# Graph attention layer, then eight expert feed-forward blocks, over 2048 nodes

A Trainium2 kernel in raw Bass, and a series of changes to it. Each change is traced through the code, then its result is given.

The kernel is written engine by engine inside one block, and every order between engines comes from named semaphores with computed counts. A first loop over 16 row tiles normalises `x`, transposes it, and multiplies it into per-head features and scores, while the adjacency rows are transposed into a mask. A second loop over 8 head pairs builds split fp16 weights in `w_att`, compares scores into `g_f8`, masks them on the vector engine and accumulates the matmuls in eight PSUM banks. A third loop over 8 experts applies projections, two layer normalisations and a feed-forward network, with weight chunks double buffered in `w_stage`. Buffers such as `w_prod`, `ps_tr`, `g_f8` and the PSUM banks are reused, and counts such as `w_ready`, `tr_free`, `g_free` and `seq_evac` say when a reuse is allowed.

## The inputs

The reference program's inputs, by name, type and shape:

~~~text
x: float32 [2048, 512]
adj: float32 [2048, 2048]
L0_gnn_W_seq: float32 [512, 512]
L0_gnn_a1: float32 [32]
L0_gnn_a2: float32 [32]
L0_gnn_W_out: float32 [512, 512]
L0_gnn_b_out: float32 [512]
L0_ffn_ln_g: float32 [512]
L0_ffn_ln_b: float32 [512]
L0_ffn_attn_w: float32 [512, 512]
L0_ffn_attn_b: float32 [512]
L0_ffn_gate_w: float32 [512, 8]
L0_ffn_w1: float32 [8, 512, 2048]
L0_ffn_b1: float32 [8, 2048]
L0_ffn_w2: float32 [8, 2048, 512]
L0_ffn_b2: float32 [8, 512]
L0_ffn_next_w: float32 [512, 512]
L0_ffn_next_b: float32 [512]
~~~

## The kernel

This version passes the check below. Parts that the changes do not touch are left out, as marked.

~~~python
from contextlib import ExitStack
import concourse.bass as bass
from concourse import mybir
F32 = mybir.dt.float32
F16 = mybir.dt.float16
BF16 = mybir.dt.bfloat16
F8 = mybir.dt.float8e4
U8 = mybir.dt.uint8
U32 = mybir.dt.uint32
ALU = mybir.AluOpType
ACT = mybir.ActivationFunctionType
AX = mybir.AxisListType
P = 128
N = 2048
D = 512
H = 16
DH = D // H
V1 = DH + 1
T = N // P
K = D // P
E = 8
F = 2048
FT = F // P
HALF = N // 2
PAIRS = H // 2
VEC = E * K + 2 * K
EPS = 1e-5
WS = 2.0 ** 10
XS = 2.0 ** 8
HS = 2.0 ** 6
KAPPA = 2.0 ** 10
BIG = 2.0 ** 100
NEG1 = 184.0
POS1 = 56.0
DVE_CMP = {(0, 1), (1, 1), (2, 1)}
def gat_moe_kernel(nc, x, adj, w_seq, a1, a2, w_out, b_out, ln_g, ln_b, attn_w, attn_b, w1, b1,
                   w2, b2, next_w, next_b, out):
    ctx = ExitStack()
    with ctx:
        def sb(name, shape, dt):
            return ctx.enter_context(nc.sbuf_tensor(name, shape, dt))
        def sem(name):
            return ctx.enter_context(nc.semaphore(name))
        def view(region, start, dt, *dims):
            size = {F32: 4, F16: 2, BF16: 2, F8: 1, U8: 1, U32: 4}[dt]
            n = size
            for d in dims:
                n *= d
            ap = region[:, start:start + n].bitcast(dt)
            names = [f"d{i}" for i in range(len(dims))]
            if len(dims) > 1:
                ap = ap.rearrange(f"p ({' '.join(names)}) -> p {' '.join(names)}",
                                  **dict(zip(names[1:], dims[1:])))
            return ap
# ... lines 55 to 139 left out
        s1T_dram = nc.dram_tensor("s1T_dram", (H, N), F32, kind="Internal").ap()
        ps = ctx.enter_context(nc.psum_tensor("ps", [P, 8, 512], F32))
# ... lines 142 to 159 left out
        xn_ready, xT_done, xhi_done, xlo_done = sem("xn_ready"), sem("xT_done"), sem("xhi_done"), sem("xlo_done")
        s_done, seq_done, s_evac, seq_evac = sem("s_done"), sem("seq_done"), sem("s_evac"), sem("seq_evac")
        adj_cast, lonely_done, adj_bin = sem("adj_cast"), sem("lonely_done"), sem("adj_bin")
        adjT_a, adjT_b, mask_dve, mask_act = sem("adjT_a"), sem("adjT_b"), sem("mask_dve"), sem("mask_act")
# ... lines 164 to 166 left out
        s1_row_in = [sem(f"s1_row_in{b}") for b in range(2)]
        thr_ready, w_prod_step, w_ready = sem("thr_ready"), sem("w_prod_step"), sem("w_ready")
        act_cmp, dve_cmp, g_ready, g_free = sem("act_cmp"), sem("dve_cmp"), sem("g_ready"), sem("g_free")
        acc_done, lo_copied, acc_free = sem("acc_done"), sem("lo_copied"), sem("acc_free")
        acc_scaled, num_done = sem("acc_scaled"), sem("num_done")
        rows_in = sem("rows_in")
        w_in = [sem(f"w_in{s}") for s in range(2)]
        whi_done, wlo_done = sem("whi_done"), sem("wlo_done")
        rden_done, hid_ready, x_res_in = sem("rden_done"), sem("hid_ready"), sem("x_res_in")
        tr_done, tr_hi, tr_free = sem("tr_done"), sem("tr_hi"), sem("tr_free")
        mo_done, mo_free, ma_done, ma_free = sem("mo_done"), sem("mo_free"), sem("ma_done"), sem("ma_free")
        nx_done, nx_free = sem("nx_done"), sem("nx_free")
        neg_ready, en_ready, elu_step = sem("neg_ready"), sem("en_ready"), sem("elu_step")
        norm_step, norm_sqrt, xh_ready = sem("norm_step"), sem("norm_sqrt"), sem("xh_ready")
        xl_hi_done, xl_lo_done, xa_ready = sem("xl_hi_done"), sem("xl_lo_done"), sem("xa_ready")
        h_done, h_gelu, hhi_done, hlo_done = sem("h_done"), sem("h_gelu"), sem("hhi_done"), sem("hlo_done")
        y_done, y_free, yhi_done, ylo_done = sem("y_done"), sem("y_free"), sem("yhi_done"), sem("ylo_done")
        og_ready, out_ready, out_stored = sem("og_ready"), sem("out_ready"), sem("out_stored")
        def settle(eng):
            eng.nop(nofuse=True)
        block = ctx.enter_context(nc.Block())
        @block.sync
        def _(sp):
            for i in range(4):
                if i == 1:
                    sp.dma_start(wseq_f, w_seq.rearrange("(k p) n -> p k n", p=P)).then_inc(wseq_in, 16)
                    sp.dma_start(a_row[:, 0, :], a1.partition_broadcast(P)).then_inc(a_in, 16)
                    sp.dma_start(a_row[:, 1, :], a2.partition_broadcast(P)).then_inc(a_in, 16)
                sp.dma_start(x_all[:, 4 * i:4 * i + 4, :], x_t[:, 4 * i:4 * i + 4, :]).then_inc(x_in[i], 16)
            for u in range(2):
                sp.dma_start(adj_f[u], adj_t[:, u, :]).then_inc(adj_in[u], 16)
            with sp.Fori(1, T // 2) as i:
                for u in range(2):
                    sp.wait_ge(adj_cast, 2 * i + u - 1)
                    sp.dma_start(adj_f[u], adj_t[:, 2 * i + u, :]).then_inc(adj_in[u], 16)
            def load_s1_row(q, b):
                sp.dma_start(s1_row[b], s1T_dram[bass.ds(2 * q, 2), b * HALF:(b + 1) * HALF]
                             .partition_broadcast(P)).then_inc(s1_row_in[b], 16)
            sp.wait_ge(s1T_out, 16)
            sp.wait_ge(wother_step, 9)
            for b in range(2):
                load_s1_row(0, b)
            with sp.Fori(1, PAIRS) as q:
                for b in range(2):
                    sp.wait_ge(act_cmp, 16 * q + 8 * b - 8)
                    sp.wait_ge(dve_cmp, 16 * q + 8 * b - 8)
                    load_s1_row(q, b)
            sp.wait_ge(act_cmp, 16 * PAIRS)
            sp.wait_ge(dve_cmp, 16 * PAIRS)
            def load_chunk(e, c, first=False):
                if not first:
                    sp.wait_ge(wlo_done, 8 * e + c - 1)
                src = w1_c[:, e, c] if c < 4 else w2_c[:, e, c - 4]
                sp.dma_start(w_stage[c % 2], src).then_inc(w_in[c % 2], 16)
            for c in range(8):
                load_chunk(0, c, first=(c < 2))
                if c == 1:
                    sp.wait_ge(num_done, 4 * PAIRS)
                    for row, src in ((bout_row, b_out), (battn_row, attn_b), (bnext_row, next_b)):
                        sp.dma_start(row, src.partition_broadcast(P)).then_inc(rows_in, 16)
                    sp.dma_start(x_res, x_e[:, :, 0, :]).then_inc(x_res_in, 16)
            with sp.Fori(1, E) as e:
                for c in range(8):
                    load_chunk(e, c)
                    if c == 0:
                        sp.wait_ge(xl_lo_done, e)
                        sp.dma_start(x_res, x_e[:, :, e, :]).then_inc(x_res_in, 16)
        @block.gpsimd
        def _(pool):
            pool.memset(ident[:, :], 0.0).then_inc(ident_made, 1)
            pool.memset(ident_b[:, :], 0.0).then_inc(ident_made, 1)
            pool.wait_ge(ident_made, 2)
            for m in (ident, ident_b):
                pool.affine_select(out=m[:, :], in_=m[:, :], compare_op=ALU.not_equal, fill=1.0, base=0,
                                   pattern=[[-1, P]], channel_multiplier=1).then_inc(ident_made, 1)
            pool.dma_start(b1_rows, b1.rearrange("e (f p) -> (e f) p", p=P)).then_inc(cols_in, 16)
            pool.dma_start(vec_rows[0:E * K], b2.rearrange("e (k p) -> (e k) p", p=P)).then_inc(cols_in, 16)
            pool.dma_start(vec_rows[E * K:E * K + K], ln_g.rearrange("(k p) -> k p", p=P)).then_inc(cols_in, 16)
            pool.dma_start(vec_rows[E * K + K:VEC], ln_b.rearrange("(k p) -> k p", p=P)).then_inc(cols_in, 16)
            for i, w in enumerate((w_out, attn_w, next_w)):
                hi, lo = fixed[i]
                flat_hi, flat_lo = (a.rearrange("p k n -> p (k n)") for a in (hi, lo))
                if i:
                    pool.wait_ge(wother_step, 3 * i)
                pool.dma_start(wother_f.rearrange("p (k n) -> p k n", k=K),
                               w.rearrange("(k p) n -> p k n", p=P)).then_inc(wother_in, 16)
                pool.wait_ge(wother_in, 16 * (i + 1))
                pool.tensor_scalar(wother_f, wother_f, WS, 1.0, ALU.mult, ALU.mult).then_inc(wother_step, 1)
                pool.wait_ge(wother_step, 3 * i + 1)
                pool.tensor_copy(flat_hi, wother_f).then_inc(wother_step, 1)
                pool.wait_ge(wother_step, 3 * i + 2)
                pool.tensor_tensor(flat_lo, wother_f, flat_hi, ALU.subtract).then_inc(wother_step, 1)
            pool.wait_ge(sT_evac, T)
            pool.dma_start(s1T_dram, s1T[0:H, :]).then_inc(s1T_out, 16)
            pool.wait_ge(smax_done, 1)
            pool.partition_all_reduce(smax_all[:, :], smax[:, :], P, bass.bass_isa.ReduceOp.max)\
                .then_inc(smax_all_done, 1)
            with pool.Fori(0, E) as e:
                pool.wait_ge(out_ready, e + 1)
                pool.dma_start(out_e[:, :, e, :], y_rows).then_inc(out_stored, 16)
            pool.wait_ge(out_stored, 16 * E)
        @block.tensor
        def _(pe):
            def three(outp, a_hi, a_lo, b_hi, b_lo, start, stop, **kw):
                pe.matmul(outp, a_hi, b_hi, start=start, stop=False, **kw)
                pe.matmul(outp, a_hi, b_lo, start=False, stop=False, **kw)
                return pe.matmul(outp, a_lo, b_hi, start=False, stop=stop, **kw)
            pe.wait_ge(ident_made, 4)
            pe.wait_ge(cols_in, 64)
            pe.transpose(ps[:, 7, 0:P], b1_rows, ident[:, :])
            pe.transpose(ps[:, 7, P:P + VEC], vec_rows[0:VEC], ident[0:VEC, 0:VEC]).then_inc(cols_turned, 1)
            def lead(t, u, first=False):
                pe.wait_ge(xn_ready, t + 1)
                if not first:
                    pe.wait_ge(xlo_done, t - 1)
                for k in range(K):
                    last = pe.transpose(ps[:, u, k * P:(k + 1) * P], xn0[u][:, k * P:(k + 1) * P], ident[:, :])
                last.then_inc(xT_done, 1)
            def lag(t, u, first=False):
                pe.wait_ge(xlo_done, t + 1)
                if not first:
                    pe.wait_ge(s_evac, t)
                else:
                    pe.wait_ge(wseq_lo_done, 1)
                    pe.wait_ge(wa_step, 6)
                    pe.wait_ge(cols_evac, 3)
                for k in range(K):
                    last = three(ps[:, 4, 0:2 * H], xnT_hi[u][:, k], xnT_lo[u][:, k], wa_hi[:, k], wa_lo[:, k],
                                 k == 0, k == K - 1)
                last.then_inc(s_done, 1)
                if not first:
                    pe.wait_ge(seq_evac, t - 1)
                for k in range(K):
                    last = three(ps[:, 2 + u, :], xnT_hi[u][:, k], xnT_lo[u][:, k], wseq_hi[:, k], wseq_lo[:, k],
                                 k == 0, k == K - 1)
                last.then_inc(seq_done, 1)
                pe.wait_ge(adj_bin, t + 1)
                for half, (read, done) in enumerate(((mask_dve, adjT_a), (mask_act, adjT_b))):
                    if not first:
                        pe.wait_ge(read, t)
                    for j in range(8):
                        jj = 8 * half + j
                        last = pe.transpose(ps_adjT[half][:, j, :], adj_b[u][:, jj * P:(jj + 1) * P], ident_b[:, :])
                    last.then_inc(done, 1)
                pe.wait_ge(s_evac, t + 1)
                if not first:
                    pe.wait_ge(sT_evac, t)
                pe.transpose(ps[0:H, 5, 0:P], s1_now[u][:, :], ident[:, :]).then_inc(sT_done, 1)
            lead(0, 0, first=True)
            lead(1, 1, first=True)
            lag(0, 0, first=True)
            with pe.Fori(0, T // 2 - 1) as i:
                lead(2 * i + 2, 0)
                lag(2 * i + 1, 1)
                lead(2 * i + 3, 1)
                lag(2 * i + 2, 0)
            lag(T - 1, 1)
            def pair(q, wb, first=False):
                w = w_att[wb]
                pe.wait_ge(w_ready, 2 * q + 2)
                for b in range(2):
                    for g in range(2):
                        group = 4 * q + 2 * b + g
                        if not (first and b == 0):
                            pe.wait_ge(acc_free, group - 1)
                        else:
                            pe.wait_ge(mask_act, T)
                            pe.wait_ge(mask_dve, T)
                            pe.wait_ge(coef_step, 9)
                        for c in range(T // 2):
                            if g == 0:
                                pe.wait_ge(g_ready, 16 * q + 8 * b + c + 1)
                            if g == 0 or c == 0:
                                settle(pe)
                            for j in (2 * c, 2 * c + 1):
                                for a in range(4):
                                    acc = ps[:, 4 * g + a, 0:8 * V1]
                                    cols = slice((4 * g + a) * P, (4 * g + a + 1) * P)
                                    for hh in range(2):
                                        last_g = pe.matmul(acc[:, hh * 4 * V1:(hh + 1) * 4 * V1],
                                                           g_f8[b][:, j, hh, cols], w[:, j, hh, :],
                                                           start=(j == 0 and hh == 0), stop=False,
                                                           skip_group_check=True)
                                    rows = slice(b * HALF + (4 * g + a) * P, b * HALF + (4 * g + a + 1) * P)
                                    last_m = pe.matmul(acc.rearrange("p (x k c) -> p x k c", k=2, c=V1)[:, :, 1, :],
                                                       mask_f8[:, j, rows],
                                                       w[:, j].rearrange("p h (x k c) -> p (h x) k c", k=2, c=V1)[:, :, 1, :],
                                                       start=False, stop=(j == T - 1), skip_group_check=True)
                            if g == 1:
                                last_g.then_inc(g_free, 1)
                        last_m.then_inc(acc_done, 1)
            pair(0, 0, first=True)
            pair(1, 1)
            with pe.Fori(0, PAIRS // 2 - 1) as i:
                pair(2 * i + 2, 0)
                pair(2 * i + 3, 1)
            def transpose_rows(src, n, ready, count):
                pe.wait_ge(ready, count)
                pe.wait_ge(tr_free, n)
                for k in range(K):
                    for u in range(2):
                        last = pe.transpose(ps_tr[:, k, u * P:(u + 1) * P], src[:, u, k * P:(k + 1) * P], ident[:, :])
                last.then_inc(tr_done, 1)
            def project(a_hi, a_lo, b_hi, b_lo, done):
                for u in range(2):
                    for k in range(K):
                        rows = slice(u * P, (u + 1) * P)
                        last = three(ps_mm[:, u, :], a_hi[:, k, rows], a_lo[:, k, rows], b_hi[:, k], b_lo[:, k],
                                     k == 0, k == K - 1)
                last.then_inc(done, 1)
            def w1_tiles(e, fp, first=False):
                c = fp // 2
                if fp % 2 == 0:
                    pe.wait_ge(wlo_done, 8 * e + c + 1)
                if fp == 0:
                    pe.wait_ge(tr_free, 3 * e + 3)
                if not (first and fp < 2):
                    pe.wait_ge(h_gelu, 8 * e + fp - 1)
                for f in range(2):
# ... lines 386 to 390 left out
            def w2_chunk(e, c):
# ... lines 392 to 402 left out
                last.then_inc(y_done, 1)
            def step(e, ffn=True, ahead=True, first=False):
                n = e + 1
                if ahead:
# ... lines 407 to 410 left out
                if ahead:
                    pe.wait_ge(tr_free, 3 * n + 1)
                    if ffn and not first:
                        pe.wait_ge(nx_free, e)
# ... lines 415 to 446 left out
        def _(act):
            act.wait_ge(wseq_in, 16)
            act.activation(wseq_hi, wseq_f, ACT.Copy, scale=WS).then_inc(wseq_hi_done, 1)
            act.wait_ge(ln_step, 3)
            act.activation(ln_s[:, :], ln_v[:, :], ACT.Sqrt).then_inc(sqrt_done, 1)
            def cast(t, u, count, first=False):
                act.wait_ge(adj_in[u], 16 * count)
                if not first:
                    act.wait_ge(adjT_b, t - 1)
                act.activation(adj_b[u], adj_f[u], ACT.Copy, accum_out=rowsum[:, u:u + 1]).then_inc(adj_cast, 1)
            def lead(t, u, first=False):
                act.wait_ge(xT_done, t + 1)
                if not first:
                    act.wait_ge(seq_done, t - 1)
                act.activation(xnT_hi[u].rearrange("p k c -> p (k c)"), ps[:, u, :], ACT.Copy, scale=XS)\
                    .then_inc(xhi_done, 1)
            def lag(t):
                act.wait_ge(adjT_b, t + 1)
                act.activation(mask_u8[:, 8:16, bass.ds(t * P, P)], ps_adjT[1], ACT.Copy, scale=NEG1)\
                    .then_inc(mask_act, 1)
                act.wait_ge(sT_done, t + 1)
                act.activation(s1T[0:H, bass.ds(t * P, P)], ps[0:H, 5, 0:P], ACT.Copy).then_inc(sT_evac, 1)
            cast(0, 0, 1, first=True)
            cast(1, 1, 1, first=True)
            lead(0, 0, first=True)
            lead(1, 1, first=True)
            lag(0)
            with act.Fori(0, T // 2 - 1) as i:
# ... lines 475 to 487 left out
            def copy_low(q, b, g):
                group = 4 * q + 2 * b + g
                act.wait_ge(acc_done, group + 1)
                act.activation(acc_lo[g], ps[:, 4 * g:4 * g + 4, 0:8 * V1]
                               .rearrange("p a (h x c) -> p a h x c", h=2, x=2)[:, :, :, 1, :], ACT.Copy)\
                    .then_inc(lo_copied, 1)
            def compare_unit(q, b, tb, evac, free):
                act.wait_ge(s1_row_in[b], 16 * (q + 1))
                for c in range(T // 2):
                    if evac and c in (0, 4):
                        copy_low(q - 1, b, c // 4)
                    if free:
                        act.wait_ge(g_free, 16 * (q - 1) + 8 * b + c + 1)
                    if free or c == 0:
                        settle(act)
                    for j in (2 * c, 2 * c + 1):
                        for hh in range(2):
                            if (j % 4, hh) not in DVE_CMP:
                                last = act.activation(g_f8[b][:, j, hh, :], s1_row[b][:, hh, :], ACT.Sigmoid,
                                                      bias=thr_now[tb][:, 1, j, hh:hh + 1], scale=BIG,
                                                      saturate=False)
                    last.then_inc(act_cmp, 1)
            def pair(q, tb, evac=True):
                act.wait_ge(thr_ready, q + 1)
                for b in range(2):
                    compare_unit(q, b, tb, evac, evac)
            act.wait_ge(adjT_b, T)
            pair(0, 0, evac=False)
            pair(1, 1)
            with act.Fori(0, PAIRS // 2 - 1) as i:
                pair(2 * i + 2, 0)
                pair(2 * i + 3, 1)
            for b in range(2):
                for g in range(2):
                    copy_low(PAIRS - 1, b, g)
            def split_chunk(e, c, first=False):
                act.wait_ge(w_in[c % 2], 16 * (4 * e + c // 2 + 1))
                if not first:
                    if c < 4:
                        act.wait_ge(h_done, 8 * (e - 1) + 2 * c + 2)
                    else:
                        act.wait_ge(y_done, 4 * (e - 1) + c - 3)
                act.activation(wpart_hi[c], w_stage[c % 2], ACT.Copy, scale=WS).then_inc(whi_done, 1)
            def transposed_hi(dst, n):
                act.wait_ge(tr_done, n + 1)
                act.activation(dst, ps_tr, ACT.Copy, scale=XS).then_inc(tr_hi, 1)
            def gelu(e, fp, first=False):
                act.wait_ge(h_done, 8 * e + fp + 1)
                if not (first and fp < 2):
                    act.wait_ge(hlo_done, 8 * e + fp - 1)
                for f in range(2):
                    bias = b1_col[:, bass.ds(e, 1), 2 * fp + f:2 * fp + f + 1].rearrange("p a b -> p (a b)")
                    last = act.activation(h_f[fp % 2][:, f, :], ps_h[fp % 2][:, f, :], ACT.Gelu,
                                          bias=bias, scale=1.0 / (WS * XS))
                last.then_inc(h_gelu, 1)
            def norm_root(n):
                act.wait_ge(norm_step, n)
                act.activation(ln_s[:, 0:2], ln_v[:, 0:2], ACT.Sqrt).then_inc(norm_sqrt, 1)
            def step(e, ffn=True, ahead=True, first=False):
                n = e + 1
                if ahead:
# ... lines 549 to 568 left out
                if ahead:
                    split_chunk(n, 2, not ffn)
                    act.wait_ge(tr_free, 3 * n + 2)
                    act.activation(xlT_hi, xl, ACT.Copy, scale=XS).then_inc(xl_hi_done, 1)
                if ffn:
                    gelu(e, 6)
# ... lines 575 to 592 left out
        def _(dve):
            def inverse_std(v, s, t, r, step, at, root, root_at):
                dve.wait_ge(root, root_at)
                dve.reciprocal(t, s).then_inc(step, 1)
                dve.wait_ge(step, at + 1)
                dve.tensor_tensor(t, t, v, ALU.mult).then_inc(step, 1)
                dve.wait_ge(step, at + 2)
                dve.tensor_tensor(t, t, s, ALU.add).then_inc(step, 1)
                dve.wait_ge(step, at + 3)
                dve.reciprocal(r, t).then_inc(step, 1)
                dve.wait_ge(step, at + 4)
# ... lines 604 to 614 left out
            dve.wait_ge(wseq_hi_done, 1)
            dve.scalar_tensor_tensor(wseq_lo, wseq_f, WS, wseq_hi, ALU.mult, ALU.subtract).then_inc(wseq_lo_done, 1)
            dve.wait_ge(a_in, 32)
            for i in range(2):
# ... lines 619 to 624 left out
            wa_flat, wah_flat, wal_flat = (wa_f.rearrange("p k i h -> p (k i h)"),
                                           wa_hi.rearrange("p k c -> p (k c)"), wa_lo.rearrange("p k c -> p (k c)"))
            dve.tensor_scalar(wah_flat, wa_flat, WS, None, ALU.mult).then_inc(wa_step, 1)
            dve.wait_ge(wa_step, 5)
            dve.scalar_tensor_tensor(wal_flat, wa_flat, WS, wah_flat, ALU.mult, ALU.subtract).then_inc(wa_step, 1)
            dve.memset(seqv[:, :, DH::V1], 1.0)
            dve.wait_ge(cols_turned, 1)
            dve.tensor_copy(b1_col[:, :, :].rearrange("p e f -> p (e f)"), ps[:, 7, 0:P]).then_inc(cols_evac, 1)
            dve.tensor_scalar(vec_col[:, 0:E * K], ps[:, 7, P:P + E * K], HS, None, ALU.mult).then_inc(cols_evac, 1)
            dve.tensor_copy(vec_col[:, E * K:VEC], ps[:, 7, P + E * K:P + VEC]).then_inc(cols_evac, 1)
            dve.wait_ge(ln_step, 3)
            inverse_std(ln_v[:, :], ln_s[:, :], ln_t[:, :], ln_r[:, :], ln_step, 3, sqrt_done, 1)
            def lead_xn(t, u, first=False):
                if not first:
                    dve.wait_ge(xT_done, t - 1)
                mean = mv[:, bass.ds(t, 1), 0:1].rearrange("p a b -> p (a b)")
                dve.tensor_scalar(xn0[u], x_all[:, bass.ds(t, 1), :].rearrange("p t d -> p (t d)"), mean,
                                  ln_r[:, bass.ds(t, 1)], ALU.subtract, ALU.mult).then_inc(xn_ready, 1)
            def lead_adj(t, u):
                dve.wait_ge(adj_cast, t + 1)
                dve.tensor_scalar(lonely[:, u:u + 1], rowsum[:, u:u + 1], 0.5, None, ALU.is_lt).then_inc(lonely_done, 1)
                dve.wait_ge(lonely_done, t + 1)
                dve.tensor_scalar(adj_b[u], adj_b[u], lonely[:, u:u + 1], None, ALU.max).then_inc(adj_bin, 1)
            def lead_lo(t, u):
                dve.wait_ge(xhi_done, t + 1)
                dve.scalar_tensor_tensor(xnT_lo[u].rearrange("p k c -> p (k c)"), ps[:, u, :], XS,
                                         xnT_hi[u].rearrange("p k c -> p (k c)"), ALU.mult, ALU.subtract)\
                    .then_inc(xlo_done, 1)
            def lag_mask(t):
                dve.wait_ge(adjT_a, t + 1)
                dve.tensor_scalar(mask_u8[:, 0:8, bass.ds(t * P, P)], ps_adjT[0], NEG1, None, ALU.mult)\
                    .then_inc(mask_dve, 1)
            def lag_seq(t, u):
                dve.wait_ge(s_done, t + 1)
                dve.tensor_scalar(s1_now[u][:, :], ps[:, 4, 0:H], 1.0 / (WS * XS), None, ALU.mult)
                dve.tensor_scalar(s12[:, bass.ds(t, 1), :].rearrange("p t h -> p (t h)"), ps[:, 4, 0:2 * H],
                                  1.0 / (WS * XS), None, ALU.mult).then_inc(s_evac, 1)
                dve.wait_ge(seq_done, t + 1)
                dve.tensor_scalar(seqv[:, bass.ds(t, 1), :].rearrange("p t (h c) -> p (t h) c", c=V1)[:, :, 0:DH],
                                  ps[:, 2 + u, :].rearrange("p (h c) -> p h c", c=DH),
                                  1.0 / (WS * XS), None, ALU.mult).then_inc(seq_evac, 1)
            lead_xn(0, 0, first=True)
            lead_xn(1, 1, first=True)
            lead_adj(0, 0)
            lead_adj(1, 1)
            lead_lo(0, 0)
            lead_lo(1, 1)
# ... lines 672 to 686 left out
            for kind, factor in ((0, -1.0), (1, BIG)):
                dve.tensor_scalar(thr[:, :, kind].rearrange("p q t h -> p t q h"), by_pair, factor, None, ALU.mult)\
                    .then_inc(coef_step, 1)
            dve.wait_ge(smax_all_done, 1)
            top = smax_all[:, :].unsqueeze(1).to_broadcast([P, T, H])
            dve.tensor_tensor(su, s2, top, ALU.subtract).then_inc(coef_step, 1)
            dve.tensor_tensor(st_a, s1, top, ALU.add).then_inc(coef_step, 1)
            dve.wait_ge(coef_step, 4)
# ... lines 695 to 697 left out
            dve.wait_ge(exp_done, 2)
            dve.tensor_scalar(e_b, e_b, KAPPA, None, ALU.mult).then_inc(coef_step, 1)
            dve.tensor_scalar(e_d, e_d, -KAPPA, None, ALU.mult).then_inc(coef_step, 1)
            dve.wait_ge(seq_evac, T)
            dve.wait_ge(coef_step, 8)
            dve.wait_ge(exp_done, 4)
            dve.tensor_copy(rden[:, :, :], s12[:, 0:2, 0:H]).then_inc(coef_step, 1)
            def make_w(q, wb):
                dve.tensor_copy(thr_now[wb][:, :, :, :].rearrange("p k t h -> p (k t h)"),
                                thr[:, bass.ds(q, 1)].rearrange("p q k t h -> p (q k t h)")).then_inc(thr_ready, 1)
                for jb in range(2):
                    js = slice(8 * jb, 8 * jb + 8)
                    dve.wait_ge(w_ready, 2 * q + jb)
                    v = seqv[:, js, bass.ds(2 * q * V1, 2 * V1)].rearrange("p t (h c) -> p t h c", c=V1)
                    for kind, coef in ((0, e_b), (1, e_d)):
                        f = coef[:, js, bass.ds(2 * q, 2)].unsqueeze(3).to_broadcast([P, 8, 2, V1])
                        dve.tensor_tensor(w_prod[:, :, :, kind * V1:(kind + 1) * V1], v, f, ALU.mult)\
                            .then_inc(w_prod_step, 1)
                    dve.wait_ge(w_prod_step, 6 * q + 3 * jb + 2)
                    hi, lo = w_att[wb][:, js, :, 0:2 * V1], w_att[wb][:, js, :, 2 * V1:4 * V1]
                    dve.tensor_copy(hi, w_prod).then_inc(w_prod_step, 1)
                    dve.wait_ge(w_prod_step, 6 * q + 3 * jb + 3)
                    dve.tensor_tensor(lo, w_prod, hi, ALU.subtract).then_inc(w_ready, 1)
            def acc_add(q, b, g):
                group = 4 * q + 2 * b + g
                dve.wait_ge(lo_copied, group + 1)
                dve.tensor_tensor(acc_s[g], ps[:, 4 * g:4 * g + 4, 0:8 * V1]
                                  .rearrange("p a (h x c) -> p a h x c", h=2, x=2)[:, :, :, 0, :],
                                  acc_lo[g], ALU.add).then_inc(acc_free, 1)
            def acc_scale(q, b, g):
                group = 4 * q + 2 * b + g
                dve.wait_ge(acc_free, group + 1)
                s = acc_s[g].rearrange("p a h (k c) -> p a (h k) c", c=V1)
                t0 = 8 * b + 4 * g
                coef = a_c[:, t0:t0 + 4].rearrange("p t h k -> p t (h k)")[:, :, bass.ds(4 * q, 4)]
                dve.tensor_tensor(s, s, coef.unsqueeze(3).to_broadcast([P, 4, 4, V1]), ALU.mult)\
                    .then_inc(acc_scaled, 1)
            def acc_sum(q, b, g):
                group = 4 * q + 2 * b + g
                dve.wait_ge(acc_scaled, group + 1)
                t0 = 8 * b + 4 * g
                dst = seqv[:, t0:t0 + 4, bass.ds(2 * q * V1, 2 * V1)].rearrange("p t (h c) -> p t h c", c=V1)
                dve.tensor_tensor(dst, acc_s[g][:, :, :, 0:V1], acc_s[g][:, :, :, V1:2 * V1], ALU.add)\
                    .then_inc(num_done, 1)
            def mask_chunk(q, b, c):
                dve.wait_ge(act_cmp, 16 * q + 8 * b + c + 1)
                dve.wait_ge(dve_cmp, 16 * q + 8 * b + c + 1)
                g = g_u32[b][:, 2 * c:2 * c + 2]
                m = mask_u32[:, 2 * c:2 * c + 2, b * HALF // 4:(b + 1) * HALF // 4]
                dve.tensor_tensor(g, g, m.unsqueeze(2).to_broadcast([P, 2, 2, HALF // 4]), ALU.bitwise_and)\
                    .then_inc(g_ready, 1)
            def unit(q, b, tb, evac):
# ... lines 750 to 763 left out
                mask_chunk(q, b, T // 2 - 1)
            def pair(q, wb, evac=True):
                make_w(q, wb)
                for b in range(2):
                    unit(q, b, wb, evac)
            dve.wait_ge(mask_act, T)
            dve.wait_ge(mask_dve, T)
            pair(0, 0, evac=False)
            pair(1, 1)
            with dve.Fori(0, PAIRS // 2 - 1) as i:
# ... lines 774 to 781 left out
            def tiles(e, n=H * V1):
                return rows[:, :, bass.ds(e, 1), 0:n].rearrange("p u t c -> p u (t c)")
            def split_chunk(n, c):
                dve.wait_ge(whi_done, 8 * n + c + 1)
                dve.scalar_tensor_tensor(wpart_lo[c], w_stage[c % 2], WS, wpart_hi[c], ALU.mult, ALU.subtract)\
                    .then_inc(wlo_done, 1)
            def transposed_lo(dst, hi, n):
                flat = "p k c -> p (k c)"
                dve.wait_ge(tr_hi, n)
                dve.scalar_tensor_tensor(dst.rearrange(flat), ps_tr.rearrange(flat), XS, hi.rearrange(flat),
                                         ALU.mult, ALU.subtract).then_inc(tr_free, 1)
            def hidden(e):
                num = tiles(e).rearrange("p u (h c) -> p u h c", c=V1)
                dve.reciprocal(rden[:, :, :], num[:, :, :, DH]).then_inc(rden_done, 1)
                dve.wait_ge(rden_done, e + 1)
                dve.tensor_tensor(hid.rearrange("p u (h c) -> p u h c", c=DH), num[:, :, :, 0:DH],
                                  rden[:, :, :].unsqueeze(3).to_broadcast([P, 2, H, DH]), ALU.mult)\
                    .then_inc(hid_ready, 1)
            def elu_in(e):
                dve.wait_ge(mo_done, e + 1)
                dve.scalar_tensor_tensor(z, ps_mm, 1.0 / (WS * XS), bout_row.unsqueeze(1).to_broadcast([P, 2, D]),
                                         ALU.mult, ALU.add).then_inc(mo_free, 1)
                dve.wait_ge(mo_free, e + 1)
                dve.tensor_scalar(en, z, 0.0, None, ALU.min).then_inc(neg_ready, 1)
            def statistics(src, at):
                settle(dve)
                for u in range(2):
                    last = dve.bn_stats(stats[:, u, :], src[:, u, :])
                last.then_inc(norm_step, 1)
                dve.wait_ge(norm_step, at + 1)
                settle(dve)
                for u in range(2):
                    last = dve.bn_aggr(mv[:, u, :], stats[:, u, :])
                last.then_inc(norm_step, 1)
                dve.wait_ge(norm_step, at + 2)
                dve.tensor_scalar(ln_v[:, 0:2], mv[:, 0:2, 1], 0.25, 0.25 * EPS, ALU.mult, ALU.add)\
                    .then_inc(norm_step, 1)
                dve.wait_ge(norm_step, at + 3)
            def normalise(dst, src, at, root_at):
                inverse_std(ln_v[:, 0:2], ln_s[:, 0:2], ln_t[:, 0:2], ln_r[:, 0:2], norm_step, at + 3,
                            norm_sqrt, root_at)
                for u in range(2):
                    last = dve.tensor_scalar(dst[:, u, :], src[:, u, :], mv[:, u, 0:1], ln_r[:, u:u + 1],
                                             ALU.subtract, ALU.mult)
                return last
            def elu_out(e):
                dve.wait_ge(en_ready, e + 1)
                dve.scalar_tensor_tensor(z, z, 0.0, en, ALU.max, ALU.add).then_inc(elu_step, 1)
                dve.wait_ge(elu_step, 2 * e + 1)
                dve.wait_ge(x_res_in, 16 * (e + 1))
                x1 = tiles(e, D)
                dve.scalar_tensor_tensor(x1, z, -1.0, x_res, ALU.add, ALU.add).then_inc(elu_step, 1)
                dve.wait_ge(elu_step, 2 * e + 2)
                statistics(x1, 15 * e)
            def norm_1(e):
                normalise(xn, tiles(e, D), 15 * e, 2 * e + 1).then_inc(norm_step, 1)
                dve.wait_ge(norm_step, 15 * e + 8)
                statistics(xn, 15 * e + 8)
            def norm_2(e):
                normalise(z, xn, 15 * e + 8, 2 * e + 2).then_inc(xh_ready, 1)
            def gain(e):
                dve.wait_ge(tr_done, 3 * e + 2)
                for k in range(K):
                    last = dve.tensor_scalar(xl[:, k, :], ps_tr[:, k, :], g_col[:, k:k + 1], b_col[:, k:k + 1],
                                             ALU.mult, ALU.add)
                last.then_inc(tr_free, 1)
            def gain_lo(e):
                dve.wait_ge(xl_hi_done, e + 1)
                dve.scalar_tensor_tensor(xlT_lo, xl, XS, xlT_hi, ALU.mult, ALU.subtract).then_inc(xl_lo_done, 1)
            def dense_out(e):
                dve.wait_ge(ma_done, e + 1)
                dve.scalar_tensor_tensor(z, ps_mm, 1.0 / (WS * XS), battn_row.unsqueeze(1).to_broadcast([P, 2, D]),
                                         ALU.mult, ALU.add).then_inc(ma_free, 1)
                dve.wait_ge(ma_free, e + 1)
                dve.tensor_tensor(z, z, xn, ALU.add).then_inc(xa_ready, 1)
            def split_h(e, fp):
                dve.wait_ge(h_gelu, 8 * e + fp + 1)
                dve.wait_ge(y_done, 4 * e)
                pair_of = slice(2 * fp, 2 * fp + 2)
                dve.tensor_scalar(h_hi[:, pair_of], h_f[fp % 2], HS, None, ALU.mult).then_inc(hhi_done, 1)
                dve.wait_ge(hhi_done, 8 * e + fp + 1)
                dve.scalar_tensor_tensor(h_lo[:, pair_of], h_f[fp % 2], HS, h_hi[:, pair_of],
                                         ALU.mult, ALU.subtract).then_inc(hlo_done, 1)
            def y_out(e):
                dve.wait_ge(y_done, 4 * e + 4)
                dve.wait_ge(out_stored, 16 * e)
                for k in range(K):
                    bias = b2_col[:, bass.ds(e, 1), k:k + 1].rearrange("p a b -> p (a b)")
                    last = dve.tensor_scalar(y_f[:, k, :], ps_y[:, k, :], 1.0 / WS, bias, ALU.mult, ALU.add)
                last.then_inc(y_free, 1)
                dve.wait_ge(y_free, e + 1)
                dve.tensor_copy(yT_hi, y_f).then_inc(yhi_done, 1)
                dve.wait_ge(yhi_done, e + 1)
                dve.tensor_tensor(yT_lo, y_f, yT_hi, ALU.subtract).then_inc(ylo_done, 1)
            def next_out(e):
                dve.wait_ge(nx_done, e + 1)
                dve.scalar_tensor_tensor(y_rows, ps_mm, 1.0 / (WS * HS), bnext_row.unsqueeze(1).to_broadcast([P, 2, D]),
                                         ALU.mult, ALU.add).then_inc(nx_free, 1)
            def residual_out(e):
                dve.wait_ge(og_ready, e + 1)
                dve.tensor_tensor(y_rows, y_rows, tiles(e, D), ALU.add).then_inc(out_ready, 1)
            def step(e, ffn=True, ahead=True):
                n = e + 1
                if ahead:
# ... lines 886 to 939 left out
_USED = ["x", "adj", "L0_gnn_W_seq", "L0_gnn_a1", "L0_gnn_a2", "L0_gnn_W_out", "L0_gnn_b_out",
         "L0_ffn_ln_g", "L0_ffn_ln_b", "L0_ffn_attn_w", "L0_ffn_attn_b", "L0_ffn_w1", "L0_ffn_b1",
         "L0_ffn_w2", "L0_ffn_b2", "L0_ffn_next_w", "L0_ffn_next_b"]
def kernel(**inputs):
# ... lines 944 to 948 left out
    for name in _USED:
        a = _np.ascontiguousarray(inputs[name])
        arrays[f"in_{name}"] = a
        args.append(nc.dram_tensor(f"in_{name}", a.shape, mybir.dt.from_np(a.dtype), kind="ExternalInput").ap())
    out = nc.dram_tensor("out_rows", (N, D), F32, kind="ExternalOutput").ap()
# ... lines 954 to 957 left out
~~~

## The check

Each version is built for the chip and then run in the instruction-level simulator with its race detector on. The run must end, and the outputs must be finite and agree with the reference within bounds. A version can fail by a data race (a PSUM bank conflict among them), a semaphore race, a deadlock, NaN or inf, wrong values, a read of memory that it has not written, or a refusal by the build. The simulator fills memory that was never written with NaN and refuses most reads of bytes that still belong to an earlier tile.

## Change 1, to the kernel above

~~~diff
--- before.py
+++ after.py
@@ -323,7 +323,7 @@
             lag(T - 1, 1)
             def pair(q, wb, first=False):
                 w = w_att[wb]
-                pe.wait_ge(w_ready, 2 * q + 2)
+                pe.wait_ge(w_ready, q + 1)
                 for b in range(2):
                     for g in range(2):
                         group = 4 * q + 2 * b + g
@@ -336,8 +336,6 @@
                         for c in range(T // 2):
                             if g == 0:
                                 pe.wait_ge(g_ready, 16 * q + 8 * b + c + 1)
-                            if g == 0 or c == 0:
-                                settle(pe)
                             for j in (2 * c, 2 * c + 1):
                                 for a in range(4):
                                     acc = ps[:, 4 * g + a, 0:8 * V1]
~~~

The change lowers the tensor engine's wait on `w_ready` in `pair` from `2 * q + 2` to `q + 1` and drops the `settle(pe)` call before the matmuls. Two things are to be checked: whether both halves of `w_att[wb]` are written before any matmul of pair `q` reads them, and whether the matmuls reading `g_f8[b]` start only once the preceding waits are met.

`make_w(q, wb)` posts `w_ready` once per half, so pair `q` brings it to `2 * q + 1` and `2 * q + 2`. For `q` equal to 0, a wait for `q + 1` covers only the first half. The first matmul of the pair also stands behind `pe.wait_ge(g_ready, 16 * q + 8 * b + c + 1)`, which is `16 * q + 1` there. `mask_chunk` posts `g_ready`, 8 chunks for each of two `b`, so that count belongs to pair `q`. The vector engine's `pair` issues `make_w(q, wb)` before `unit(q, b, wb, evac)`. Its queue is strict FIFO, so both subtractions into `lo` are complete when the count arrives.

`settle` is only `eng.nop(nofuse=True)` and carries no semaphore. The `g_ready` wait stays in front of each chunk's matmuls for `g == 0`, and the Trainium skill's page "TensorE: Matmul & The Clock Gate" states that MATMULs start in program order. For `g == 1` the same chunks were awaited in the `g == 0` pass, since one `mask_chunk` covers all `HALF` columns.

Verdict: it passes the check.

Result: the version passed the check.

## Change 2, on top of change 1

~~~diff
--- before.py
+++ after.py
@@ -336,6 +336,8 @@
                         for c in range(T // 2):
                             if g == 0:
                                 pe.wait_ge(g_ready, 16 * q + 8 * b + c + 1)
+                            if g == 0 or c == 0:
+                                settle(pe)
                             for j in (2 * c, 2 * c + 1):
                                 for a in range(4):
                                     acc = ps[:, 4 * g + a, 0:8 * V1]
@@ -705,7 +707,6 @@
                                 thr[:, bass.ds(q, 1)].rearrange("p q k t h -> p (q k t h)")).then_inc(thr_ready, 1)
                 for jb in range(2):
                     js = slice(8 * jb, 8 * jb + 8)
-                    dve.wait_ge(w_ready, 2 * q + jb)
                     v = seqv[:, js, bass.ds(2 * q * V1, 2 * V1)].rearrange("p t (h c) -> p t h c", c=V1)
                     for kind, coef in ((0, e_b), (1, e_d)):
                         f = coef[:, js, bass.ds(2 * q, 2)].unsqueeze(3).to_broadcast([P, 8, 2, V1])
@@ -715,7 +716,8 @@
                     hi, lo = w_att[wb][:, js, :, 0:2 * V1], w_att[wb][:, js, :, 2 * V1:4 * V1]
                     dve.tensor_copy(hi, w_prod).then_inc(w_prod_step, 1)
                     dve.wait_ge(w_prod_step, 6 * q + 3 * jb + 3)
-                    dve.tensor_tensor(lo, w_prod, hi, ALU.subtract).then_inc(w_ready, 1)
+                    last = dve.tensor_tensor(lo, w_prod, hi, ALU.subtract)
+                last.then_inc(w_ready, 1)
             def acc_add(q, b, g):
                 group = 4 * q + 2 * b + g
                 dve.wait_ge(lo_copied, group + 1)
~~~

The change restores `settle(pe)`, removes the vector engine's wait on `w_ready` in `make_w`, and increments `w_ready` once per pair instead of once per half. Two things are to be checked: whether each overwrite of `w_prod` comes after the earlier subtraction into `lo` has read it, and whether `w_ready` at `q + 1` means that both halves of `w_att[wb]` are written.

`w_prod` is one buffer, refilled for each `jb`. For `q` 0 and `jb` 0, the two multiplications bring `w_prod_step` to 2, the copy into `hi` brings it to 3, and the subtraction into `lo` starts after `dve.wait_ge(w_prod_step, 6 * q + 3 * jb + 3)`, that is 3. This subtraction reads all of `w_prod` and now posts nothing, because `last` is replaced on the second trip. The next instruction is the `jb` 1 multiplication for `kind` 0, which writes `w_prod` with no wait before it. The latest count waited for, 3, covers the copy and not the subtraction. The Trainium skill's page "VectorE: DVE Perf Modes" says that a next op that is not held starts before the pipe empties, so queue position does not show that the read has finished.

`w_ready` is posted only by the `jb` 1 subtraction, once per pair, and the `jb` 0 subtraction is ahead of it in a strict FIFO. At `q + 1` both halves of `w_att[wb]` are written, so this place holds. The unsynchronised write to `w_prod` remains.

Verdict: it fails with a data race.

Result: the version failed with a data race.

~~~text
RaceCondition: Single-core race (core 0)
WRITE(region_x) without proper synchronization with prior op READ(region_x) which is DVE instruction #191, but this WRITE is only synchronized with DVE instructions through #190.
Prior Instruction I-6527 : DVE TensorTensor wait:S[w_prod_step]>=3 out=[dt.float16@region_x_set+8258:[[18752, 128], [132, 16], [1, 66]]] in=[dt.float32@region_x_set+8320:[[9376, 128], [1, 1056]], dt.float16@region_x_set+8192:[[18752, 128], [132, 16], [1, 66]]] op=AluOpType.subtract 
Current Instruction I-6528 : DVE TensorTensor out=[dt.float32@region_x_set+8320:[[9376, 128], [66, 16], [1, 33]]] in=[dt.float32@region_s_set+4224:[[8448, 128], [528, 8], [1, 66]], dt.float32@region_c_set+640:[[1536, 128], [16, 8], [1, 2], [0, 33]]] op=AluOpType.mult  update:S[w_prod_step]++1
~~~

## Change 3, on top of change 1

This one passes the check and is taken as given; a later change starts from it.

~~~diff
--- before.py
+++ after.py
@@ -323,7 +323,7 @@
             lag(T - 1, 1)
             def pair(q, wb, first=False):
                 w = w_att[wb]
-                pe.wait_ge(w_ready, q + 1)
+                pe.wait_ge(w_ready, 2 * q + 2)
                 for b in range(2):
                     for g in range(2):
                         group = 4 * q + 2 * b + g
@@ -496,8 +496,6 @@
                         copy_low(q - 1, b, c // 4)
                     if free:
                         act.wait_ge(g_free, 16 * (q - 1) + 8 * b + c + 1)
-                    if free or c == 0:
-                        settle(act)
                     for j in (2 * c, 2 * c + 1):
                         for hh in range(2):
                             if (j % 4, hh) not in DVE_CMP:
~~~

## Change 4, to the kernel above

~~~diff
--- before.py
+++ after.py
@@ -804,12 +804,10 @@
                 dve.wait_ge(mo_free, e + 1)
                 dve.tensor_scalar(en, z, 0.0, None, ALU.min).then_inc(neg_ready, 1)
             def statistics(src, at):
-                settle(dve)
                 for u in range(2):
                     last = dve.bn_stats(stats[:, u, :], src[:, u, :])
                 last.then_inc(norm_step, 1)
                 dve.wait_ge(norm_step, at + 1)
-                settle(dve)
                 for u in range(2):
                     last = dve.bn_aggr(mv[:, u, :], stats[:, u, :])
                 last.then_inc(norm_step, 1)
~~~

The change removes both `settle(dve)` calls from `statistics`, one before the `bn_stats` loop and one before the `bn_aggr` loop. Two things are to be checked: whether both `bn_stats` instructions read `src` only after the write that produced it is complete, and whether both `bn_aggr` instructions read `stats` only after `norm_step` has reached `at + 1`.

`statistics` is called with two sources. In `elu_out`, `x1` is written by one instruction that brings `elu_step` to `2 * e + 2`, and `dve.wait_ge(elu_step, 2 * e + 2)` precedes the call. In `norm_1`, `normalise` writes `xn` in two instructions and the second posts `norm_step`. On top of `15 * e`, the count is 3 from the first `statistics`, 4 from `inverse_std` and 1 from this post, which is the awaited `15 * e + 8`. The vector queue is strict FIFO, so the first half of `xn` is complete by then as well. Both `bn_stats` instructions sit behind these waits.

Inside `statistics`, the `bn_stats` for `u` 1 posts `norm_step` to `at + 1`, and the one for `u` 0 is ahead of it in the same queue. `dve.wait_ge(norm_step, at + 1)` stands directly before the `bn_aggr` loop. The first `bn_aggr` is behind that wait, and the second is behind the first in the FIFO. `settle` only issued `eng.nop(nofuse=True)`, a sequencer instruction without a semaphore, so the counts and the order are unchanged.

Verdict: it passes the check.

Result: the version passed the check.

## Change 5, on top of change 3

~~~diff
--- before.py
+++ after.py
@@ -182,8 +182,6 @@
         h_done, h_gelu, hhi_done, hlo_done = sem("h_done"), sem("h_gelu"), sem("hhi_done"), sem("hlo_done")
         y_done, y_free, yhi_done, ylo_done = sem("y_done"), sem("y_free"), sem("yhi_done"), sem("ylo_done")
         og_ready, out_ready, out_stored = sem("og_ready"), sem("out_ready"), sem("out_stored")
-        def settle(eng):
-            eng.nop(nofuse=True)
         block = ctx.enter_context(nc.Block())
         @block.sync
         def _(sp):
@@ -323,7 +321,7 @@
             lag(T - 1, 1)
             def pair(q, wb, first=False):
                 w = w_att[wb]
-                pe.wait_ge(w_ready, 2 * q + 2)
+                pe.wait_ge(w_ready, q + 1)
                 for b in range(2):
                     for g in range(2):
                         group = 4 * q + 2 * b + g
@@ -703,7 +701,6 @@
                                 thr[:, bass.ds(q, 1)].rearrange("p q k t h -> p (q k t h)")).then_inc(thr_ready, 1)
                 for jb in range(2):
                     js = slice(8 * jb, 8 * jb + 8)
-                    dve.wait_ge(w_ready, 2 * q + jb)
                     v = seqv[:, js, bass.ds(2 * q * V1, 2 * V1)].rearrange("p t (h c) -> p t h c", c=V1)
                     for kind, coef in ((0, e_b), (1, e_d)):
                         f = coef[:, js, bass.ds(2 * q, 2)].unsqueeze(3).to_broadcast([P, 8, 2, V1])
@@ -800,12 +797,10 @@
                 dve.wait_ge(mo_free, e + 1)
                 dve.tensor_scalar(en, z, 0.0, None, ALU.min).then_inc(neg_ready, 1)
             def statistics(src, at):
-                settle(dve)
                 for u in range(2):
                     last = dve.bn_stats(stats[:, u, :], src[:, u, :])
                 last.then_inc(norm_step, 1)
                 dve.wait_ge(norm_step, at + 1)
-                settle(dve)
                 for u in range(2):
                     last = dve.bn_aggr(mv[:, u, :], stats[:, u, :])
                 last.then_inc(norm_step, 1)
~~~

The change deletes `settle` and its calls in `statistics`, lowers the tensor engine's `w_ready` wait to `q + 1`, and removes the vector engine's `w_ready` wait in `make_w`. Two things are to be checked: whether each overwrite of `w_prod` follows the earlier subtraction's read of it, and whether both halves of `w_att[wb]` are written before the matmuls of pair `q` read them.

In `make_w` one `w_prod` serves both values of `jb`. With `q` 0, the `jb` 0 trip posts `w_prod_step` three times: two multiplications and the copy into `hi`. The subtraction waits for 3, reads `w_prod` and `hi`, and posts `w_ready` to 1. The `jb` 1 trip then begins with the `kind` 0 multiplication, which writes `w_prod`. With `dve.wait_ge(w_ready, 2 * q + jb)` gone, no line of `make_w` uses that post. The next wait, `w_prod_step` at 5, comes after both multiplications. The last count seen is 3, from the copy, so the subtraction's read can be open while its source is overwritten. With no wait or explicit drain between them, a vector instruction that is not held is not ordered after the completion of the one before it.

The tensor engine's `q + 1` admits the pair after one half when `q` is 0, but its first matmul also waits for `g_ready` at `16 * q + 1`. `mask_chunk` posts that after `make_w(q, wb)` in a strict FIFO, so both halves of `w_att[wb]` are written. The deleted nops carried no counts. What is left is the unordered overwrite of `w_prod`.

Verdict: it fails with a data race.

Result: the version failed with a data race.

~~~text
RaceCondition: Single-core race (core 0)
WRITE(region_x) without proper synchronization with prior op READ(region_x) which is DVE instruction #191, but this WRITE is only synchronized with DVE instructions through #190.
Prior Instruction I-6405 : DVE TensorTensor wait:S[w_prod_step]>=3 out=[dt.float16@region_x_set+8258:[[18752, 128], [132, 16], [1, 66]]] in=[dt.float32@region_x_set+8320:[[9376, 128], [1, 1056]], dt.float16@region_x_set+8192:[[18752, 128], [132, 16], [1, 66]]] op=AluOpType.subtract  update:S[w_ready]++1
Current Instruction I-6406 : DVE TensorTensor out=[dt.float32@region_x_set+8320:[[9376, 128], [66, 16], [1, 33]]] in=[dt.float32@region_s_set+4224:[[8448, 128], [528, 8], [1, 66]], dt.float32@region_c_set+640:[[1536, 128], [16, 8], [1, 2], [0, 33]]] op=AluOpType.mult  update:S[w_prod_step]++1
~~~
